# A change to a kernel

A Trainium2 kernel in raw Bass. Each change is traced through the code before it is run; then its result is given, and at the end why.

## The inputs

From the reference program:

~~~python
kernel_name = 'mk_gps_d1_gnn_r8_277ce3'
~~~

The reference program's inputs, by name, type and shape:

~~~text
x: float32 [3750, 512]
src: int32 [123750]
dst: int32 [123750]
L0_gnn_W1: float32 [512, 512]
L0_gnn_b1: float32 [512]
L0_gnn_gamma1: float32 [512]
L0_gnn_beta1: float32 [512]
L0_gnn_W2: float32 [512, 512]
L0_gnn_b2: float32 [512]
L0_gnn_gamma2: float32 [512]
L0_gnn_beta2: float32 [512]
L0_mix_Wq: float32 [512, 512]
L0_mix_bq: float32 [512]
L0_mix_Wk: float32 [512, 512]
L0_mix_bk: float32 [512]
L0_mix_Wv: float32 [512, 512]
L0_mix_bv: float32 [512]
L0_mix_Wo: float32 [512, 512]
L0_mix_bo: float32 [512]
L0_mix_bn_scale: float32 [512]
L0_mix_bn_bias: float32 [512]
L0_mix_bn_mean: float32 [512]
L0_mix_bn_var: float32 [512]
L0_ffn_weight: float32 [512, 512]
~~~

## The kernel

This version passes the check below. Parts that the changes do not touch are left out, as marked.

~~~python
from contextlib import ExitStack
import concourse.bass as bass
from concourse import mybir
ALU = mybir.AluOpType
ACT = mybir.ActivationFunctionType
AX = mybir.AxisListType
F32 = mybir.dt.float32
F16 = mybir.dt.float16
BF16 = mybir.dt.bfloat16
I32 = mybir.dt.int32
RMAX = bass.bass_isa.ReduceOp.max
RADD = bass.bass_isa.ReduceOp.add
P = 128
N = 3750
D = 512
K = D // P
T = -(-N // P)
# ... lines 18 to 27 left out
ACT_SPAN = 1
# ... lines 29 to 47 left out
F_U, F_G, F_S, F_Y1, F_Y2, X_SC, X_F, W_SC, BQBK, A_X, TMP, TMP2 = range(24, 36)
# ... lines 49 to 51 left out
def low_part(dve, parts, raw, scale):
    return dve.scalar_tensor_tensor(out=parts[:, 1], in0=raw, scalar=scale, in1=parts[:, 0],
                                    op0=ALU.mult, op1=ALU.subtract)
def split_weight(dve, parts, raw, scale, link):
    link(dve.tensor_scalar(parts[:, 0], raw, scale, None, ALU.mult))
    link(low_part(dve, parts, raw, scale))
def store_tiles(sp, ready, start, store, stored, free):
    def one(t, b):
        sp.wait_ge(ready, t + (start + 1))
        store(t, b).then_inc(stored[b], 16)
    one(0, 0)
    with sp.Fori(0, LOOPS) as i:
        for b in (1, 0):
            one(i * 2 + (2 - b), b)
            sp.wait_ge(stored[1 - b], i * 16 + 16)
            sp.sem_inc(free, 1)
    one(T - 1, 1)
# ... lines 69 to 76 left out
def gps_layer_kernel(nc, x, edges, ends, w, out):
# ... lines 78 to 81 left out
    out_t = out.rearrange("(t p) d -> t p d", p=P)
    ctx = ExitStack()
    with ctx:
        def sb(name, shape, dt=F32):
            return ctx.enter_context(nc.sbuf_tensor(name, shape, dt))
        def sem(name):
            return ctx.enter_context(nc.semaphore(name))
# ... lines 89 to 115 left out
        namax = sb("namax", [P, T])
# ... lines 117 to 134 left out
        ps = ctx.enter_context(nc.psum_tensor("ps", [P, 8, 512], F32))
# ... lines 136 to 138 left out
        xnew = regionB[:, :].rearrange("p (t n) -> p t n", t=T)
        def z32(at, n):
            return regionZ[:, at:at + n]
        def c(i):
            return sc[:, i:i + 1]
# ... lines 144 to 214 left out
        with nc.Block() as block:
            @block.sync
            def _(sp):
                sp.dma_start(ends_i, ends.rearrange("(a n) -> a n", a=1).to_broadcast([P, NS])).then_inc(last_loaded, 16)
                with nc.allow_non_contiguous_dma(reason="four vectors of 512 words down the partitions"):
                    for r, name in enumerate(("bq", "bk", "bv", "var")):
                        sp.dma_start(bcols[:, r], w[name].rearrange("(k p) -> p k", p=P)).then_inc(cols_loaded, 16)
                for i, name in ((WQ, "Wq"), (WK, "Wk"), (WV, "Wv"), (WO, "Wo"), (W1, "W1"), (W2, "W2"), (WF, "Wf")):
                    sp.dma_start(wraw[:, i], w[name].rearrange("(k p) n -> p k n", p=P)).then_inc(wsem[i], 16)
                for r, name in ((BO, "bo"), (MEAN, "mean"), (SCALE, "scale"), (BIAS, "bias")):
                    sp.dma_start(mixrows[:, r], w[name].rearrange("(a n) -> a n", a=1).to_broadcast([P, D])
                                 ).then_inc(mixrows_loaded, 16)
                for r, name in ((B1, "b1"), (G1, "g1"), (BE1, "be1"), (B2, "b2"), (G2, "g2"), (BE2, "be2")):
                    sp.dma_start(rows[:, r], w[name].rearrange("(a n) -> a n", a=1).to_broadcast([P, D])
                                 ).then_inc(rows_loaded, 16)
                sp.wait_ge(prep_turned, NJ)
                for b in range(2):
                    sp.dma_start(xin[:, b], x_t[b]).then_inc(norm_x[b], 16)
            @block.gpsimd
            def _(pool):
# ... lines 235 to 264 left out
            def _(pe):
# ... lines 266 to 317 left out
            def _(act):
                for j in range(3 * K):
                    m, i = divmod(j, K)
                    act.wait_ge(weights_turned, j + 1)
                    act.copy(wt[:, m, i, :], ps[:, 2 + j % 6, :]).then_inc(weights_turned_out, 1)
                for a in range(K):
                    act.wait_ge(weights_made, a + 1)
                    act.copy(mraw[:, a, :], ps[:, a, :]).then_inc(weights_out, 1)
                for j in range(NJ):
                    g, s = divmod(j, SPAN)
                    act.wait_ge(prep_turned, j + 1)
                    act.copy(code[:, s, g * PW:(g + 1) * PW], ps[:, j % 2, 0:PW])
                    act.activation(low[:, s, g * PW:(g + 1) * PW], ps[:, j % 2, P:P + PW], ACT.Copy,
                                   scale=-1.0 if s < ACT_SPAN else 1.0).then_inc(prep_kept, 1)
                act.wait_ge(weights_scales, 1)
                for parts, raw, s in ((w12parts, wraw[:, W1], S_W1), (mparts, mraw, S_M)):
                    act.activation(parts[:, 0], raw, ACT.Copy, scale=c(s)).then_inc(weights_high, 1)
            @block.vector
            def _(dve):
# ... lines 337 to 359 left out
                def largest(i, ap):
                    return dve.tensor_reduce(wide[:, i:i + 1], ap, AX.X, ALU.max, apply_absolute_value=True)
# ... lines 362 to 453 left out
        with nc.Block() as block:
            @block.sync
            def _(sp):
                store_tiles(sp, norm_added, 0, lambda t, b: sp.dma_start(
                    mix_dram[bass.ds(t, 1)].rearrange("t p n -> (t p) n"), ubuf[:, b]), norm_u, norm_ufree)
            @block.gpsimd
            def _(pool):
                def root(t, b):
                    pool.wait_ge(norm_var, t + 1)
                    pool.tensor_tensor(xrstd[:, bass.ds(t, 1)], veps[:, b:b + 1], half[:, 0:1], ALU.pow
                                       ).then_inc(norm_rstd, 1)
                def keep(t, b):
                    one = bass.ds(t, 1)
                    pool.wait_ge(norm_bias, t + 1)
                    pool.tensor_copy(xmean[:, one], aggr[:, b, 0:1])
                    pool.tensor_copy(rowbias[:, one], xdot[:, b:b + 1]).then_inc(norm_kept, 1)
                def add_bias(t, b):
                    pool.wait_ge(norm_ubuf, t + 3)
                    pool.tensor_tensor(ubuf[:, b], ubuf[:, b], bvorow, ALU.add).then_inc(norm_added, 1)
                root(0, 0)
                root(1, 1)
                keep(0, 0)
                root(2, 0)
                with pool.Fori(0, LOOPS - 1) as i:
                    for b in (1, 0):
                        keep(i * 2 + (2 - b), b)
                        root(i * 2 + (4 - b), b)
                        add_bias(i * 2 + (1 - b), 1 - b)
                keep(T - 3, 1)
                root(T - 1, 1)
                for t in (T - 2, T - 1):
                    keep(t, t % 2)
                for t in range(T - 4, T):
                    add_bias(t, t % 2)
            @block.vector
            def _(dve):
# ... lines 490 to 498 left out
                def normalise(t, b):
# ... lines 500 to 504 left out
                    dve.tensor_tensor_reduce(out=junk, in0=xn[:, b], in1=wqbkrow, scale=1.0, scalar=0.0,
# ... lines 506 to 527 left out
            def _(act):
                def load(t, b):
                    act.dma_start(xin[:, b], x_t[bass.ds(t, 1)].rearrange("t p n -> (t p) n")).then_inc(norm_x[b], 16)
                def high_parts(t, b):
                    act.wait_ge(norm_turned, t + 3)
                    act.activation(xparts[:, 0, :, bass.ds(t * P, P)], ps[:, b, :].rearrange("p (k n) -> p k n", k=K),
                                   ACT.Copy, scale=XSCALE).then_inc(norm_xh, 1)
                def product(t, b):
                    act.wait_ge(norm_wvo, t + 1)
                    act.wait_ge(norm_ufree, t + 1)
                    act.activation(ubuf[:, b], ps[:, 4 + b, :], ACT.Copy, scale=c(F_U)).then_inc(norm_ubuf, 1)
# ... lines 539 to 556 left out
            def _(pe):
                def turn(t, b):
                    pe.wait_ge(norm_xn, t + 1)
                    pe.wait_ge(norm_xl, t + 1)
                    for k in range(K):
                        ins = pe.transpose(ps[:, b, k * P:(k + 1) * P], xn[:, b, k * P:(k + 1) * P], ident[:])
                    ins.then_inc(norm_turned, 1)
                def multiply(t, b):
                    pe.wait_ge(norm_xl, t + 3)
                    pe.wait_ge(norm_ubuf, t + 1)
                    split_product(pe, ps[:, 4 + b, :], xparts, bass.ds(t * P, P), wvoparts).then_inc(norm_wvo, 1)
                pe.sem_inc(norm_turned, 2)
                pe.sem_inc(norm_xl, 2)
                pe.sem_inc(norm_ubuf, 2)
                turn(0, 0)
                with pe.Fori(0, LOOPS) as i:
                    for b in range(2):
                        turn(i * 2 + (b + 1), 1 - b)
                        multiply(i * 2 + b, b)
                turn(T - 1, 1)
                multiply(T - 2, 0)
                multiply(T - 1, 1)
# ... lines 579 to 633 left out
        with nc.Block() as block:
            @block.tensor
            def _(pe):
# ... lines 637 to 696 left out
            def _(act):
                def g_scale(t, b):
                    act.wait_ge(att_g, t + 1)
                    for j in range(K):
                        bank = ps[:, b, j * P:(j + 1) * P]
                        ins = act.activation(bank, bank, ACT.Identity, bias=cg[:, 1, j:j + 1], scale=c(F_G))
# ... lines 703 to 707 left out
                def exponentials(t, b, part):
                    act.wait_ge(att_nb, t + 1)
                    a, n = PARTS[part]
                    act.activation(score[:, b, a:a + n], score[:, b, a:a + n], ACT.Exp, bias=soft[:, b, 2:3],
                                   scale=c(F_S), accum_out=rowsums[:, b, part:part + 1]).then_inc(att_e, 1)
# ... lines 713 to 719 left out
                def source_onehots(t, u):
# ... lines 721 to 723 left out
                    act.activation(lowhot[:, u % RING, 0:ACT_SPAN], squares[:, u % 2], ACT.Relu, bias=ones[:],
                                   scale=-1.0).then_inc(att_low, 1)
# ... lines 726 to 770 left out
            def _(pool):
# ... lines 772 to 783 left out
                def root(t):
                    one = bass.ds(t, 1)
                    pool.wait_ge(att_degout, t + 2)
                    pool.tensor_tensor(dinv[:, one], deg[:, one], half[:, 0:1], ALU.pow).then_inc(dinv_ready, 1)
# ... lines 788 to 807 left out
            def _(sp):
                sp.sem_inc(att_cfree, 2)
                with sp.Fori(0, T // 2) as i:
                    for b in range(2):
                        t = i * 2 + b
                        sp.wait_ge(att_loops, t + 1)
                        sp.dma_start(counts_dram[bass.ds(t, 1)].rearrange("t p n -> (t p) n"),
                                     ctile[:, b].rearrange("p t n -> p (t n)")).then_inc(att_stored[b], 16)
                        sp.wait_ge(att_deg, t + 1)
                        sp.wait_ge(att_stored[b], i * 16 + 16)
                        sp.sem_inc(att_cfree, 1)
            @block.vector
            def _(dve):
# ... lines 821 to 833 left out
                def row_maximum(t, b, midway):
# ... lines 835 to 844 left out
                    dve.tensor_reduce(soft[:, b, 0:1], mx[:, b, 0:NG], AX.X, ALU.max).then_inc(att_m, 1)
                    dve.wait_ge(att_m, t * 2 + 1)
                    one = bass.ds(t, 1)
                    dve.tensor_scalar(soft[:, b, 1:2], soft[:, b, 0:1], c(F_S), rowbias[:, one], ALU.mult, ALU.add
                                      ).then_inc(att_m, 1)
                    dve.wait_ge(att_m, t * 2 + 2)
                    dve.tensor_tensor(soft[:, b, 2:3], rowbias[:, one], soft[:, b, 1:2], ALU.subtract
                                      ).then_inc(att_nb, 1)
                def add_columns(t, b):
                    dve.wait_ge(att_e, t * NQ + NQ)
                    dve.tensor_reduce(soft[:, b, 3:4], rowsums[:, b], AX.X, ALU.add).then_inc(att_rz, 1)
# ... lines 856 to 887 left out
                dve.tensor_reduce(missed[:, 0:1], deg[:], AX.X, ALU.add).then_inc(recount_sum, 1)
                last = N - (T - 1) * P
                for bank in range(-(-T // K)):
                    dve.wait_ge(att_col, bank + 1)
                    n = min(K, T - 1 - bank * K)
                    ins = dve.tensor_reduce(cs[:, bank * K:bank * K + n],
                                            ps[:, bank, 0:n * P].rearrange("p (t n) -> p t n", t=n), AX.X, ALU.add)
                bank, at = divmod(T - 1, K)
                link(dve.tensor_reduce(cs[0:last, T - 1:T], ps[0:last, bank, at * P:(at + 1) * P], AX.X, ALU.add))
# ... lines 897 to 940 left out
        with nc.Block() as block:
            @block.vector
            def _(dve):
# ... lines 944 to 1002 left out
            def _(pool):
                flag = must_recount(pool)
                with pool.If(flag > 0):
                    pool.iota(colwide, pattern=[[1, NP]], base=0, channel_multiplier=0,
                              allow_small_or_imprecise_dtypes=True).then_inc(recount_const, 1)
                    pool.wait_ge(recount_degout, T)
                    pool.tensor_tensor(dinv[:], deg[:], half[:], ALU.pow).then_inc(recount_again, 1)
            @block.tensor
            def _(pe):
# ... lines 1012 to 1043 left out
            def _(act):
                flag = must_recount(act)
                with act.If(flag > 0):
                    with act.Fori(0, T) as t:
                        act.wait_ge(recount_deg, t + 1)
                        act.copy(deg[:, bass.ds(t, 1)], ps[:, 0, 0:1]).then_inc(recount_degout, 1)
            @block.sync
            def _(sp):
                flag = must_recount(sp)
                with sp.If(flag > 0):
                    for r in range(-(-CHP // P)):
                        n = min(P, CHP - r * P)
                        if r > 0:
                            sp.wait_ge(recount_steps, 2 * r)
                        for v in range(2):
                            sp.dma_start(eraw[0:n, v].rearrange("p (s e) -> p s e", e=G),
                                         edges[r * P * (P // G):(r * P + n) * (P // G), v].rearrange(
                                             "(c s) e -> c s e", s=P // G)).then_inc(recount_loaded, 16)
                    sp.sem_inc(recount_free, 1)
                    with sp.Fori(0, T) as t:
                        sp.wait_ge(recount_split, t + 1)
                        one = bass.ds(t, 1)
                        for dram, h in ((counts_dram, 0), (low_counts_dram, 1)):
                            sp.dma_start(dram[one].rearrange("t p n -> (t p) n"),
                                         countparts[:, h].rearrange("p t n -> p (t n)")).then_inc(recount_stored, 16)
                        sp.wait_ge(recount_stored, t * 32 + 32)
                        sp.wait_ge(recount_deg, t + 1)
                        sp.sem_inc(recount_free, 1)
# ... lines 1072 to 1079 left out
        with nc.Block() as block:
            @block.sync
            def _(sp):
                for b in range(2):
                    first_counts(sp, conv1_c, b)
            @block.tensor
            def _(pe):
                pe.sem_inc(y1_low, 2)
                with pe.Fori(0, T // 2) as i:
                    for b in range(2):
                        t = i * 2 + b
                        pe.wait_ge(y1_low, t + 1)
                        split_product(pe, ps[:, b, :], xparts, bass.ds(t * P, P), w12parts).then_inc(y1_product, 1)
            @block.scalar
            def _(act):
                with act.Fori(0, T // 2) as i:
                    for b in range(2):
                        t = i * 2 + b
                        one = bass.ds(t, 1)
                        act.wait_ge(y1_product, t + 1)
                        act.activation(y1[:, one, 0, :].rearrange("p t n -> p (t n)"), ps[:, b, :], ACT.Copy,
                                       scale=f_y1[:, one]).then_inc(y1_high, 1)
            @block.vector
            def _(dve):
                with dve.Fori(0, T // 2) as i:
                    for b in range(2):
                        t = i * 2 + b
                        one = bass.ds(t, 1)
                        dve.wait_ge(y1_high, t + 1)
                        dve.scalar_tensor_tensor(out=y1[:, one, 1, :].rearrange("p t n -> p (t n)"), in0=ps[:, b, :],
                                                 scalar=f_y1[:, one], in1=y1[:, one, 0, :].rearrange("p t n -> p (t n)"),
                                                 op0=ALU.mult, op1=ALU.subtract).then_inc(y1_low, 1)
# ... lines 1112 to 1169 left out
        with nc.Block() as block:
            @block.sync
            def _(sp):
                sp.dma_start(w2raw, w["W2"].rearrange("(k p) n -> p k n", p=P)).then_inc(w2_loaded, 16)
                sp.dma_start(wfraw, w["Wf"].rearrange("(k p) n -> p k n", p=P)).then_inc(wf_loaded, 16)
                load_counts(sp, conv1_c, conv1_low, conv1_agg)
                for b in range(2):
                    sp.wait_ge(conv1_agg, T - 1 + b)
                    first_counts(sp, conv2_c, b)
            @block.tensor
            def _(pe):
# ... lines 1181 to 1211 left out
            def _(dve):
                def norm(t, b):
                    one = bass.ds(t, 1)
# ... lines 1215 to 1217 left out
                    dve.scalar_tensor_tensor(out=zbuf[:, b], in0=ps[:, b, :], scalar=f_z1[:, one], in1=rows[:, B1],
# ... lines 1219 to 1237 left out
                def y2_low(t, b):
                    one = bass.ds(t, 1)
                    dve.wait_ge(conv1_y2h, t + 1)
                    dve.scalar_tensor_tensor(out=y2[:, one, 1, :].rearrange("p t n -> p (t n)"), in0=ps[:, 4 + b, :],
                                             scalar=f_y2[:, one], in1=y2[:, one, 0, :].rearrange("p t n -> p (t n)"),
                                             op0=ALU.mult, op1=ALU.subtract).then_inc(conv1_y2l, 1)
                dve.wait_ge(w2_loaded, 16)
                split_weight(dve, w12parts, w2raw, c(S_W2), chain(dve, conv1_split))
                norm(0, 0)
                norm(1, 1)
                link = chain(dve, dve_steps)
                dve.wait_ge(wf_loaded, 16)
                link(dve.tensor_scalar(c(TMP), c(A_FFN), 1e-12, None, ALU.max))
                link(dve.reciprocal(c(TMP2), c(TMP)))
                link(dve.tensor_scalar(c(W_SC), c(TMP2), FP8_MAX, None, ALU.mult))
                link(dve.tensor_scalar(wtmp, wfraw, c(W_SC), FP8_MAX, ALU.mult, ALU.min))
                link(dve.tensor_scalar(wtmp, wtmp, -FP8_MAX, None, ALU.max))
                link(dve.tensor_scalar(wpow.bitcast(I32), wtmp.bitcast(I32), EXPONENT, None, ALU.bitwise_and))
                link(dve.tensor_scalar(wpow, wpow, 2.0 ** -6, 1.5 * 2.0 ** 20, ALU.max, ALU.mult))
                link(dve.tensor_tensor(wtmp, wtmp, wpow, ALU.add))
                link(dve.tensor_tensor(wffn[:], wtmp, wpow, ALU.subtract))
                with dve.Fori(0, LOOPS) as i:
                    for b in range(2):
                        h_low(i * 2 + b, b)
                        norm(i * 2 + (b + 2), b)
                        y2_low(i * 2 + b, b)
                for b in range(2):
                    h_low(T - 2 + b, b)
                    y2_low(T - 2 + b, b)
            @block.gpsimd
            def _(pool):
                with pool.Fori(0, T // 2) as i:
                    for b in range(2):
                        t = i * 2 + b
                        pool.wait_ge(conv1_var, t + 1)
                        pool.tensor_tensor(rstd_pair[:, b:b + 1], veps[:, b:b + 1], half[:, 0:1], ALU.pow
                                           ).then_inc(conv1_rstd, 1)
            @block.scalar
            def _(act):
                def gelu(t, b):
                    act.wait_ge(conv1_beta, t + 1)
                    act.wait_ge(conv1_turned, t + 1)
                    act.activation(hbuf[:, b], zbuf[:, b], ACT.Gelu).then_inc(conv1_h, 1)
                def h_high(t, b):
                    act.wait_ge(conv1_turned, t + 3)
                    act.wait_ge(conv1_w2, t + 1)
                    act.activation(hparts[:, b, 0], ps[:, 2 + b, :].rearrange("p (k n) -> p k n", k=K), ACT.Copy,
                                   scale=c(S_H)).then_inc(conv1_hh, 1)
                def y2_high(t, b):
                    one = bass.ds(t, 1)
                    act.wait_ge(conv1_w2, t + 3)
                    act.activation(y2[:, one, 0, :].rearrange("p t n -> p (t n)"), ps[:, 4 + b, :], ACT.Copy,
                                   scale=f_y2[:, one]).then_inc(conv1_y2h, 1)
                act.sem_inc(conv1_turned, 2)
                gelu(0, 0)
                h_high(0, 0)
                gelu(1, 1)
                y2_high(0, 0)
                with act.Fori(0, LOOPS) as i:
                    for b in (1, 0):
                        t = i * 2 + (2 - b)
                        h_high(t, b)
                        gelu(t + 1, 1 - b)
                        y2_high(t, b)
                h_high(T - 1, 1)
                y2_high(T - 1, 1)
        xbuf = pair_of(4864)
        mixbuf = pair_of(5888)
        xnbuf = pair_of(6912)
        dev = pair_of(7936)
        onesq2 = z32(10880, P)
        ffn_ones = sem("ffn_block_of_ones_ready")
        conv2_xu = [sem(f"conv2_x_and_mix_loaded{b}") for b in range(2)]
        conv2_low = sem("conv2_low_counts_loaded")
        conv2_agg = sem("conv2_aggregated")
        conv2_z = sem("conv2_z_ready")
        conv2_moments = sem("conv2_moments")
        conv2_var = sem("conv2_variance_plus_eps")
        conv2_rstd = sem("conv2_rstd_ready")
        conv2_norm = sem("conv2_normalised")
# ... lines 1318 to 1323 stand in the diff
        conv2_new = sem("conv2_new_x_ready")
        conv2_new_moments = sem("conv2_new_moments")
# ... lines 1326 to 1336 stand in the diff
                pe.sem_inc(conv2_z, 2)
                with pe.Fori(0, T // 2) as i:
                    for b in range(2):
                        pe.wait_ge(conv2_c[b], i * 16 + 16)
                        pe.wait_ge(conv2_z, i * 2 + (b + 1))
                        aggregate(pe, y2, i * 2 + b, b, flag, conv2_low).then_inc(conv2_agg, 1)
            @block.scalar
            def _(act):
                act.sem_inc(conv2_new, 2)
                with act.Fori(0, T // 2) as i:
                    for b in range(2):
                        t = i * 2 + b
                        one = bass.ds(t, 1)
                        act.wait_ge(conv2_new, t + 1)
                        act.dma_start(xbuf[:, b], x_t[one].rearrange("t p n -> (t p) n")).then_inc(conv2_xu[b], 16)
                        act.dma_start(mixbuf[:, b], mix_dram[one].rearrange("t p n -> (t p) n")).then_inc(conv2_xu[b], 16)
                        act.wait_ge(conv2_pre, t + 1)
                        act.activation(zbuf[:, b], zbuf[:, b], ACT.Gelu).then_inc(conv2_gelu, 1)
            @block.vector
            def _(dve):
                def first_half(t, b, i):
                    one = bass.ds(t, 1)
                    dve.wait_ge(conv2_xu[b], i * 32 + 32)
                    dve.tensor_scalar(xnbuf[:, b], xbuf[:, b], xmean[:, one], xrstd[:, one], ALU.subtract, ALU.mult
                                      ).then_inc(conv2_xn, 1)
                    dve.scalar_tensor_tensor(out=mixbuf[:, b], in0=mixbuf[:, b], scalar=mixs[:, one], in1=rows[:, MIXC],
                                             op0=ALU.mult, op1=ALU.add).then_inc(conv2_mix, 1)
                    dve.wait_ge(conv2_xn, t + 1)
                    dve.wait_ge(conv2_mix, t * 2 + 1)
                    dve.scalar_tensor_tensor(out=mixbuf[:, b], in0=mixbuf[:, b], scalar=0.0, in1=xnbuf[:, b],
                                             op0=ALU.max, op1=ALU.add).then_inc(conv2_mix, 1)
                    dve.tensor_tensor(xnbuf[:, b], xnbuf[:, b], rows[:, BE2], ALU.add).then_inc(conv2_shift, 1)
                    dve.wait_ge(conv2_agg, t + 1)
                    dve.scalar_tensor_tensor(out=zbuf[:, b], in0=ps[:, b, :], scalar=f_z2[:, one], in1=rows[:, B2],
                                             op0=ALU.mult, op1=ALU.add).then_inc(conv2_z, 1)
                    dve.wait_ge(conv2_z, t + 3)
                    dve.bn_stats(stats[:, b], zbuf[:, b]).then_inc(conv2_moments, 1)
                    wait_apart(dve, conv2_moments, t * 2 + 1, passed)
                    dve.bn_aggr(aggr[:, b], stats[:, b]).then_inc(conv2_moments, 1)
                    dve.wait_ge(conv2_moments, t * 2 + 2)
                    dve.tensor_scalar(veps[:, b:b + 1], aggr[:, b, 1:2], EPS, None, ALU.add).then_inc(conv2_var, 1)
                    dve.scalar_tensor_tensor(out=zbuf[:, b], in0=zbuf[:, b], scalar=aggr[:, b, 0:1], in1=rows[:, G2],
                                             op0=ALU.subtract, op1=ALU.mult).then_inc(conv2_norm, 1)
                    dve.wait_ge(conv2_norm, t + 1)
                    dve.wait_ge(conv2_shift, t + 1)
                    dve.wait_ge(conv2_rstd, t + 1)
                    dve.scalar_tensor_tensor(out=zbuf[:, b], in0=zbuf[:, b], scalar=rstd_pair[:, b:b + 1],
                                             in1=xnbuf[:, b], op0=ALU.mult, op1=ALU.add).then_inc(conv2_pre, 1)
                def second_half(t, b):
                    one = bass.ds(t, 1)
                    new = xnew[:, one, :].rearrange("p t n -> p (t n)")
                    dve.wait_ge(conv2_gelu, t + 1)
                    dve.wait_ge(conv2_sum, t + 1)
                    dve.tensor_tensor(new, mixbuf[:, b], zbuf[:, b], ALU.add).then_inc(conv2_new, 1)
                    wait_apart(dve, conv2_new, t + 3, passed)
                    dve.bn_stats(nst[:, b], new).then_inc(conv2_new_moments, 1)
                    wait_apart(dve, conv2_new_moments, t * 2 + 1, passed)
                    dve.bn_aggr(nag[:, b], nst[:, b]).then_inc(conv2_new_moments, 1)
                    dve.wait_ge(conv2_new_moments, t * 2 + 2)
                    dve.tensor_copy(nmean[:, one], nag[:, b, 0:1])
# ... lines 1397 to 1404 stand in the diff
                        second_half(i * 2 + b, b)
            @block.gpsimd
            def _(pool):
                pool.memset(onesq2, 1.0).then_inc(ffn_ones, 1)
                def first_half(t, b):
                    pool.wait_ge(conv2_mix, t * 2 + 2)
                    pool.tensor_tensor(mixbuf[:, b], mixbuf[:, b], xbuf[:, b], ALU.add).then_inc(conv2_sum, 1)
                    pool.wait_ge(conv2_var, t + 1)
                    pool.tensor_tensor(rstd_pair[:, b:b + 1], veps[:, b:b + 1], half[:, 0:1], ALU.pow).then_inc(conv2_rstd, 1)
                def second_half(t, b):
                    pool.wait_ge(conv2_nvar, t + 1)
                    pool.tensor_tensor(nrstd[:, bass.ds(t, 1)], nveps[:, b:b + 1], half[:, 0:1], ALU.pow
                                       ).then_inc(conv2_nrstd, 1)
                with pool.Fori(0, T // 2) as i:
                    for b in range(2):
                        first_half(i * 2 + b, b)
                        second_half(i * 2 + b, b)
        NQB = 4
        NOB = 3
        q32 = z32(0, NQB * D).rearrange("p (b n) -> p b n", b=NQB)
        qpow = z32(NQB * D, NQB * D).rearrange("p (b n) -> p b n", b=NQB)
        obuf = z32(2 * NQB * D, NOB * D).rearrange("p (b n) -> p b n", b=NOB)
        qbf = z32(5632, D).bitcast(BF16).rearrange("p (b n) -> p b n", b=2)
        qT = z32(6144, D).bitcast(BF16).rearrange("p (b k n) -> p b k n", b=2, k=K)
        qscale = z32(6656, T)
        qshift = z32(6656 + T, T)
        maxdiag = z32(11008, P)
        ffn_setup = sem("ffn_setup_steps")
        ffn_diag = sem("ffn_maxima_on_diagonal")
        ffn_all = sem("ffn_maxima_over_partitions")
        ffn_scaled = sem("ffn_scaled")
        ffn_q = sem("ffn_quantise_steps")
        ffn_big = sem("ffn_rounding_added")
        ffn_qbf = sem("ffn_rounded")
        ffn_turned = sem("ffn_transposed")
        ffn_qt = sem("ffn_transposes_copied")
        ffn_mm = sem("ffn_products")
# ... lines 1442 to 1447 stand in the diff
                dve.wait_ge(conv2_nrstd, T)
                link(dve.tensor_tensor(nshown[:], nrstd[:], rowmask[:], ALU.mult))
                link(dve.tensor_tensor(namax[:], namax[:], nshown[:], ALU.mult))
                link(dve.tensor_reduce(c(TMP), namax[:], AX.X, ALU.max))
                dve.tensor_scalar(maxdiag, ident[:], c(TMP), None, ALU.mult).then_inc(ffn_diag, 1)
                dve.wait_ge(ffn_all, 1)
                link(dve.tensor_reduce(c(A_X), ps[:, 7, 0:P], AX.X, ALU.max))
                link(dve.tensor_scalar(c(TMP), c(A_X), 1e-12, None, ALU.max))
                link(dve.reciprocal(c(TMP2), c(TMP)))
                link(dve.tensor_scalar(c(X_SC), c(TMP2), FP8_MAX, None, ALU.mult))
                link(dve.tensor_scalar(qscale, nrstd[:], c(X_SC), None, ALU.mult))
                link(dve.scalar_tensor_tensor(out=qshift, in0=nmean[:], scalar=-1.0, in1=qscale,
                                              op0=ALU.mult, op1=ALU.mult))
                link(dve.reciprocal(c(TMP), c(X_SC)))
                link(dve.reciprocal(c(TMP2), c(W_SC)))
                link(dve.tensor_tensor(c(X_F), c(TMP), c(TMP2), ALU.mult))
                def exponent(t):
                    dve.wait_ge(ffn_scaled, t + 1)
                    dve.tensor_scalar(qpow[:, t % NQB].bitcast(I32), q32[:, t % NQB].bitcast(I32), EXPONENT, None,
                                      ALU.bitwise_and).then_inc(ffn_q, 1)
                def rounding(t):
                    dve.wait_ge(ffn_q, t * 2 + 1)
                    dve.tensor_scalar(qpow[:, t % NQB], qpow[:, t % NQB], 2.0 ** -6, 1.5 * 2.0 ** 20, ALU.max, ALU.mult
                                      ).then_inc(ffn_q, 1)
                def add_big(t):
                    dve.wait_ge(ffn_q, t * 2 + 2)
                    dve.tensor_tensor(q32[:, t % NQB], q32[:, t % NQB], qpow[:, t % NQB], ALU.add).then_inc(ffn_big, 1)
                def rounded(t):
                    dve.wait_ge(ffn_big, t + 1)
# ... lines 1477 to 1488 stand in the diff
                    add_big(t)
                    if t + 1 < T:
                        exponent(t + 1)
# ... lines 1492 to 1501 stand in the diff
                pe.wait_ge(ffn_diag, 1)
                pe.matmul(ps[:, 7, 0:P], onesq2, maxdiag, start=True, stop=True).then_inc(ffn_all, 1)
                def turn(t):
                    pe.wait_ge(ffn_qbf, t + 1)
                    if t >= 2:
                        pe.wait_ge(ffn_qt, t - 1)
                    bank = ps[:, t % 2, 0:D // 2].bitcast(BF16)
                    for k in range(K):
                        ins = pe.transpose(bank[:, k * P:(k + 1) * P], qbf[:, t % 2, k * P:(k + 1) * P], identb[:])
                    ins.then_inc(ffn_turned, 1)
                def multiply(t):
                    pe.wait_ge(ffn_qt, t + 1)
                    if t >= 3:
                        pe.wait_ge(ffn_o, t - 2)
                    for k in range(K):
                        ins = pe.matmul(ps[:, 2 + t % 3, :], qT[:, t % 2, k, :], wffn[:, k, :],
                                        start=(k == 0), stop=(k == K - 1))
                    ins.then_inc(ffn_mm, 1)
                for t in range(T):
                    turn(t)
                    if t >= 1:
                        multiply(t - 1)
                multiply(T - 1)
            @block.scalar
            def _(act):
                def scaled(t):
                    if t >= NQB:
                        act.wait_ge(ffn_qbf, t - NQB + 1)
                    act.activation(q32[:, t % NQB], xnew[:, t], ACT.Identity, bias=qshift[:, t:t + 1],
                                   scale=qscale[:, t:t + 1]).then_inc(ffn_scaled, 1)
                def turned(t):
                    act.wait_ge(ffn_turned, t + 1)
                    if t >= 2:
# ... lines 1535 to 1554 stand in the diff
            "var": "L0_mix_bn_var"}
_MATRICES = {"Wq": "L0_mix_Wq", "Wk": "L0_mix_Wk", "Wv": "L0_mix_Wv", "Wo": "L0_mix_Wo", "W1": "L0_gnn_W1",
             "W2": "L0_gnn_W2", "Wf": "L0_ffn_weight"}
def kernel(**inputs):
    import numpy as np
    import concourse.bacc as bacc
    from concourse import mybir as mb
    from concourse.bass_utils import run_bass_kernel_spmd as run
    nc = bacc.Bacc("TRN2", target_bir_lowering=False, num_devices=1)
    x = np.zeros((NP, D), np.asarray(inputs["x"]).dtype)
    x[:N] = inputs["x"]
    src, dst = np.asarray(inputs["src"]), np.asarray(inputs["dst"])
    edges = np.zeros((NS + SUBS, 2, G), src.dtype)
    edges[:, 1] = 2 * NP
    for v, a in enumerate((src, dst)):
        full = E // G
        edges[:full, v] = a[:full * G].reshape(full, G)
        edges[full, v, :E - full * G] = a[full * G:]
    arrays = {"in_x": x, "in_edges": edges, "in_ends": np.ascontiguousarray(edges[:NS, 1, G - 1])}
    for short, name in {**_VECTORS, **_MATRICES}.items():
        arrays["in_" + short] = np.ascontiguousarray(inputs[name])
    aps = {k: nc.dram_tensor(k, v.shape, mb.dt.from_np(v.dtype), kind="ExternalInput").ap() for k, v in arrays.items()}
    out = nc.dram_tensor("out", (NP, D), mb.dt.float32, kind="ExternalOutput").ap()
    gps_layer_kernel(nc, aps["in_x"], aps["in_edges"], aps["in_ends"], {k[3:]: v for k, v in aps.items()}, out)
    r = run(nc, [arrays], core_ids=[0])
    return r.results[0]["out"][:N]
~~~

## The check

Each version is built for the chip and then run in the instruction-level simulator with its race detector on. The run must end, and the outputs must be finite and agree with the reference within bounds. A version can fail by a data race, a semaphore race, a deadlock, NaN or inf, wrong values, a read of memory that it has not written, or a refusal by the build. The simulator fills memory that was never written with NaN and refuses most reads of bytes that still belong to an earlier tile.

## Change 1, to the kernel above

~~~diff
--- before.py
+++ after.py
@@ -1318,6 +1318,7 @@
         conv2_xn = sem("conv2_xn_ready")
         conv2_shift = sem("conv2_xn_with_beta")
         conv2_mix = sem("conv2_mix_steps")
+        conv2_kept = sem("conv2_new_x_stored")
         conv2_pre = sem("conv2_z_with_residual")
         conv2_sum = sem("conv2_mix_with_x")
         conv2_gelu = sem("conv2_gelu_done")
@@ -1326,11 +1327,13 @@
         conv2_nvar = sem("conv2_new_variance_plus_eps")
         conv2_nrstd = sem("conv2_new_rstd")
         conv2_dev = sem("conv2_deviation")
-        conv2_amax = sem("conv2_row_maximum")
         with nc.Block() as block:
             @block.sync
             def _(sp):
                 load_counts(sp, conv2_c, conv2_low, conv2_agg)
+                for t in range(T):
+                    sp.wait_ge(conv2_new, t + 3)
+                    sp.dma_start(out_t[t], xnew[:, t]).then_inc(conv2_kept, 16)
             @block.tensor
             def _(pe):
                 flag = must_recount(pe)
@@ -1397,8 +1400,7 @@
                     dve.tensor_scalar(nveps[:, b:b + 1], nag[:, b, 1:2], EPS, None, ALU.add).then_inc(conv2_nvar, 1)
                     dve.tensor_scalar(dev[:, b], new, nag[:, b, 0:1], None, ALU.subtract).then_inc(conv2_dev, 1)
                     dve.wait_ge(conv2_dev, t + 1)
-                    dve.tensor_reduce(namax[:, one], dev[:, b], AX.X, ALU.max, apply_absolute_value=True
-                                      ).then_inc(conv2_amax, 1)
+                    dve.tensor_reduce(namax[:, one], dev[:, b], AX.X, ALU.max, apply_absolute_value=True)
                 with dve.Fori(0, T // 2) as i:
                     for b in range(2):
                         first_half(i * 2 + b, b, i)
@@ -1442,6 +1444,14 @@
         ffn_o = sem("ffn_outputs_ready")
         ffn_out = [sem(f"ffn_outputs_stored{b}") for b in range(NOB)]
         with nc.Block() as block:
+            @block.gpsimd
+            def _(pool):
+                pool.wait_ge(conv2_kept, 16 * T)
+                for t in range(T):
+                    pool.wait_ge(ffn_o, t + 1)
+                    pool.dma_start(out_t[t], obuf[:, t % NOB], accum_op=ALU.add).then_inc(ffn_out[t % NOB], 16)
+                for b in range(NOB):
+                    pool.wait_ge(ffn_out[b], 16 * (T // NOB))
             @block.vector
             def _(dve):
                 link = chain(dve, ffn_setup)
@@ -1477,12 +1487,6 @@
                     if t >= 2:
                         dve.wait_ge(ffn_turned, t - 1)
                     dve.tensor_tensor(qbf[:, t % 2], q32[:, t % NQB], qpow[:, t % NQB], ALU.subtract).then_inc(ffn_qbf, 1)
-                def output(t):
-                    dve.wait_ge(ffn_mm, t + 1)
-                    if t >= NOB:
-                        dve.wait_ge(ffn_out[t % NOB], 16 * (t // NOB))
-                    dve.scalar_tensor_tensor(out=obuf[:, t % NOB], in0=ps[:, 2 + t % 3, :], scalar=c(X_F),
-                                             in1=xnew[:, t], op0=ALU.mult, op1=ALU.add).then_inc(ffn_o, 1)
                 exponent(0)
                 rounding(0)
                 for t in range(T):
@@ -1492,10 +1496,6 @@
                     rounded(t)
                     if t + 1 < T:
                         rounding(t + 1)
-                    if t >= 2:
-                        output(t - 2)
-                for t in range(T - 2, T):
-                    output(t)
             @block.tensor
             def _(pe):
                 pe.wait_ge(ffn_ones, 1)
@@ -1535,20 +1535,22 @@
                         act.wait_ge(ffn_mm, t - 1)
                     act.copy(qT[:, t % 2].rearrange("p k n -> p (k n)"), ps[:, t % 2, 0:D // 2].bitcast(BF16)
                              ).then_inc(ffn_qt, 1)
+                def output(t):
+                    act.wait_ge(ffn_mm, t + 1)
+                    if t >= NOB:
+                        act.wait_ge(ffn_out[t % NOB], 16 * (t // NOB))
+                    act.activation(obuf[:, t % NOB], ps[:, 2 + t % 3, :], ACT.Copy, scale=c(X_F)).then_inc(ffn_o, 1)
                 act.wait_ge(ffn_setup, 9)
                 for t in range(3):
                     scaled(t)
+                act.wait_ge(ffn_setup, 12)
                 for t in range(T):
                     turned(t)
                     if t + 3 < T:
                         scaled(t + 3)
-            @block.sync
-            def _(sp):
-                for t in range(T):
-                    sp.wait_ge(ffn_o, t + 1)
-                    sp.dma_start(out_t[t], obuf[:, t % NOB]).then_inc(ffn_out[t % NOB], 16)
-                for b in range(NOB):
-                    sp.wait_ge(ffn_out[b], 16 * (T // NOB))
+                    if t >= 1:
+                        output(t - 1)
+                output(T - 1)
 _VECTORS = {"b1": "L0_gnn_b1", "g1": "L0_gnn_gamma1", "be1": "L0_gnn_beta1", "b2": "L0_gnn_b2",
             "g2": "L0_gnn_gamma2", "be2": "L0_gnn_beta2", "bq": "L0_mix_bq", "bk": "L0_mix_bk", "bv": "L0_mix_bv",
             "bo": "L0_mix_bo", "scale": "L0_mix_bn_scale", "bias": "L0_mix_bn_bias", "mean": "L0_mix_bn_mean",
~~~

### Trace

1. Hunks in order, with T = 30 (3750 rows over 128), NOB = 3 and NQB = 4.
 - Semaphores: `conv2_kept` added, `conv2_amax` removed; the total is unchanged.
 - conv2 sync: after `load_counts`, 30 DMAs `xnew[:, t]` -> `out_t[t]`, each behind `conv2_new >= t + 3`.
 - conv2 vector: the reduce into `namax` loses its increment.
 - Last block, gpsimd (new): wait for `conv2_kept`, then 30 accumulating DMAs `obuf` -> `out_t[t]`, then final waits.
 - Last block, vector: `output` and its calls are gone.
 - Last block, scalar: `output` now scales PSUM bank 2 + t%3 into `obuf`, with `wait_ge(ffn_setup, 12)` added. The sync program that stored `obuf` is removed.

2. Can the stores of `xnew` start too early? `act.sem_inc(conv2_new, 2)` runs before any x load is issued, and the vector engine increments once per tile at `dve.tensor_tensor(new, mixbuf[:, b], zbuf[:, b], ALU.add).then_inc(conv2_new, 1)`. For t = 0 the wait is 3 = 2 + 1; for t = 14 it is 17 = 2 + 15; for t = 29 it is 32 = 2 + 30, the maximum. Could three vector increments reach 3 without the scalar engine's two? The first vector instruction of a tile waits for `conv2_xu[b]`, whose DMAs the scalar engine issues after its `sem_inc`. The mix of increments is therefore fixed, and the increment rides on the writing instruction.

3. Does SP sit in front of something that needs it? `load_counts` comes first and its aggregates feed the tiles. The stores follow it, so they delay no count load. Every `conv2_new` increment of the vector engine depends on `conv2_agg`, the scalar engine and the pool, none of which waits for a store. No cycle arises.

4. Are the `xnew` bytes stable while the stores are in flight beyond the block? The previous version read `xnew[:, t]` in the last vector instructions of the kernel, so those bytes had to survive, and the printed last block writes only `regionZ` views, `namax`, `nshown`, scalar columns, `qT` and PSUM. The scalar engine's `scaled` reads `xnew`, and two readers do not conflict. Closed.

5. Is the accumulate ordered behind the plain stores in DRAM? The Trainium skill's DMA page warns that an accumulating DMA reads its destination and writes it later, so another DMA's write to those bytes must be awaited. Here `pool.wait_ge(conv2_kept, 16 * T)` waits for 480 = 30 * 16, the full total of the only increments on that semaphore. Sharing one semaphore among DMAs in flight is dangerous for intermediate values; the full total cannot be met with any part missing. Each `out_t[t]` is accumulated exactly once and different t name disjoint rows, so no two accumulates overlap. The tiles cover all 3840 rows, so the accumulate reads only written bytes.

6. Is the new DMA legal? Source `obuf` is F32 in SBUF, `[128, 512]`; destination `out` is float32 in DRAM, `[128, 512]`. Accumulation belongs to the GpSimd queue, and the issuer is `pool`. No cast, no PSUM side, no repeated destination element. Legal.

7. `namax`: was `conv2_amax` awaited anywhere? The vector program of that block is printed through its end, and the next vector block begins with `link = chain(dve, ffn_setup)` and `dve.wait_ge(conv2_nrstd, T)`; neither names it. Does the read stay ordered? Between the last reduce and `link(dve.tensor_tensor(namax[:], namax[:], nshown[:], ALU.mult))` lie the block boundary and the `nshown` multiply, itself a vector instruction. The vector page says a same-engine read-after-write can be stale with consecutive instructions, and that one intervening vector op removes it. The chain's body is left out, but the scalar engine's count of 9 shows each link counts one. The dropped increment was never a wait's source, so the ordering is the same as before. The reuse of `dev[:, b]` two tiles later likewise never depended on `conv2_amax`.

8. Does `ffn_setup >= 12` exist, and does it cover X_F? Links: nshown 1, namax 2, TMP reduce 3, (`maxdiag` goes to `ffn_diag`), A_X 4, TMP max 5, TMP2 reciprocal 6, X_SC 7, qscale 8, qshift 9, TMP reciprocal 10, TMP2 reciprocal 11, X_F 12. The old constant 9 falls on qshift as needed, and 12 is exactly `c(X_F)`. The vector engine reaches 12 without needing anything from scalar in that block: `ffn_all` comes from PE after `ffn_diag` and `ffn_ones`. No hang there, and the cross-engine read of X_F is covered.

9. Scalar order by hand.
 - t = 0: `turned(0)` needs `turn(0)`, which needs `ffn_qbf` 1, which needs `scaled(0)`, already issued. `scaled(3)` needs nothing.
 - t = 1: `turned(1)`; `scaled(4)` waits `ffn_qbf >= 1`; `output(0)` waits `ffn_mm >= 1`. PE runs turn(0), turn(1), multiply(0), and multiply(0) needs `ffn_qt >= 1`, given at t = 0.
 - t = 2: `turned(2)` needs turn(2) (`ffn_qbf` 3, `ffn_qt` 1) and `ffn_mm` 1; `output(1)` needs multiply(1), behind turn(2), with `ffn_qt` 2 given.
 - t = 15: `turned(15)`, `scaled(18)` with `ffn_qbf >= 15`, `output(14)` with `ffn_mm >= 15`. multiply(14) follows turn(15) and needs `ffn_qt` 15 and `ffn_o >= 12`; outputs 0 to 13 are already issued.
 - t = 29: `turned(29)`, `output(28)`, then `output(29)` with `ffn_mm` 30; multiply(29) needs `ffn_qt` 30, given just before.

10. Does the vector engine block that order? At t it runs add_big(t), exponent(t+1), rounded(t), rounding(t+1). exponent(t+1) needs scaled(t+1), issued by scalar in trip t-2, which needs only rounded(t-2) and turn(t-2). rounded(t) waits for `ffn_turned >= t - 1`, meaning turn(t-2). The dependencies all point backwards. With `output` removed, vector waits for less than before.

11. PSUM banks. multiply(t) writes bank 2 + t%3 after `ffn_o >= t - 2`, so output(t-3), the bank's only reader, is complete. turn(t) writes bank t%2 after `ffn_qt >= t - 1`. The scalar engine's reads of banks 0, 1 follow `ffn_turned`, and those of 2 to 4 follow `ffn_mm`. Vector reads only bank 7, during setup. No two engines meet on a bank.

12. `obuf` slots. output(3) waits `ffn_out[0] >= 16`, output(29) waits `ffn_out[2] >= 144` = nine earlier DMAs. Only one DMA per slot is in flight, since the next needs its `ffn_o`. The pool waits `ffn_o >= t + 1` before sending, and finally 160 = 16 * 10 per slot. The pool's initial wait delays only the drain; the stores depend on nothing in this block.

13. Values and operands: previously `ps * X_F + xnew`; now `ps * X_F` rounded to fp32 and added in fp32 to the stored `xnew`. Any extra rounding is tiny. `ACT.Copy` with a `[P, 1]` scale is the form used by `product`, reading PSUM and writing fp32 SBUF, which ScalarE may do.

14. Weighing: no fault follows from the printed lines. The riskiest new access is the read-modify-write of `out_t[t]` by the accumulating DMA, closed by `pool.wait_ge(conv2_kept, 16 * T)`. The remaining doubts are the uncounted last `namax` reduce across the block boundary and the builder's handling of the accumulate. The forecast is that the version passes.

Verdict before the run: it passes the check (chance of passing: 86 in 100).

### Result

The version passed the check.

## Why change 1 passed

A near version failed with a semaphore race:

~~~text
SemaphoreRace: Pool (I-7967) waits for semaphore $233 conv2_new_x_stored >= 16, which can be met by SP (I-7371) (incremented it to 16) and also by SP (I-7429) (incremented it to 480): on hardware the wait may pass after either.
~~~

From that version to this one:

~~~diff
--- before.py
+++ after.py
@@ -1447,6 +1447,6 @@
             @block.gpsimd
             def _(pool):
+                pool.wait_ge(conv2_kept, 16 * T)
                 for t in range(T):
-                    pool.wait_ge(conv2_kept, 16 * (t + 1))
                     pool.wait_ge(ffn_o, t + 1)
                     pool.dma_start(out_t[t], obuf[:, t % NOB], accum_op=ALU.add).then_inc(ffn_out[t % NOB], 16)
~~~

The risky access is the pool's `pool.dma_start(out_t[t], obuf[:, t % NOB], accum_op=ALU.add)`. It reads and rewrites DRAM rows that SP's `sp.dma_start(out_t[t], xnew[:, t]).then_inc(conv2_kept, 16)` must already have filled. The 30 stores share `conv2_kept`, and SP waits for `conv2_new` between them, never for an earlier store. Only the full total, 30 * 16 = 480, proves that any given tile has landed. `pool.wait_ge(conv2_kept, 16 * T)` asks for that total once, before the loop.

The near version asked for `16 * (t + 1)` inside the loop. Its message names the first such wait, `>= 16`, and says that it can be met by I-7371, which brought the count to 16, and also by I-7429, which brought it to 480. Those are likely the first and the last store. A count of 16 thus does not say which store finished.

The rule comes from the message and from the Trainium skill's DMA page: DMAs in flight on one semaphore fill each other's counts, and completion is not FIFO per issuing engine. The same page says that a plain write landing inside an accumulate's read and write is lost. A damaged sum on a chip from the near version is not run.

The trace in hindsight. The forecast was right. Step 5 decided it: only the full 480 is safe, intermediate values are not, and the near version's message confirms this.

Step 10 is false: `scaled(t+1)` "needs only rounded(t-2) and turn(t-2)". On the scalar queue it also stands behind `output(t-4)`, which waits for `ffn_mm >= t-3` and, from tile 3 on, for `ffn_out`. These point backwards too, so no cycle follows.

Step 12 is false: the pool's initial wait "delays only the drain". `output(3)` waits for `ffn_out[0] >= 16`, so that wait can also stall the scalar engine.

Step 3 rested partly on the left-out body of `load_counts`. The pass settles, for the checker, both doubts of step 14: the uncounted `namax` reduce and the build of the accumulate.

To carry over. When an accumulating DMA follows plain stores to the same DRAM rows, and those stores share one semaphore while several are in flight, check that it waits for their full total rather than a per-tile running count.
